# A change to a kernel

A Trainium2 kernel in raw Bass for eight cores. Each change is traced through the code before it is run; then its result is given, and at the end why.

## The inputs

From the reference program:

~~~python
kernel_name = 'mk_seq_postln_d1_jaxref_1024_c28d5e'
def setup_inputs(seed: int = 0):
    np.random.seed(seed)
    _w = jnp.asarray
    def _L0_attn_setup():
        import jax, jax.numpy as jnp
        import numpy as np
        DIM = 1024
        B, S = (4, 4096)
        key = jax.random.key(seed)
        ks = jax.random.split(key, 8)
        scale = 1.0 / np.sqrt(DIM)
        x = jax.random.normal(ks[0], (B, S, DIM), dtype=jnp.float32)
        Wk = jax.random.normal(ks[1], (DIM, DIM), dtype=jnp.float32) * scale
        Wv = jax.random.normal(ks[2], (DIM, DIM), dtype=jnp.float32) * scale
        Wr = jax.random.normal(ks[3], (DIM, DIM), dtype=jnp.float32) * scale
        Wo = jax.random.normal(ks[4], (DIM, DIM), dtype=jnp.float32) * scale
        time_decay = jax.random.normal(ks[5], (DIM,), dtype=jnp.float32) * 0.01 - 5.0
        time_first = jax.random.normal(ks[6], (DIM,), dtype=jnp.float32) * 0.01
        return {'x': x, 'Wk': Wk, 'Wv': Wv, 'Wr': Wr, 'Wo': Wo, 'time_decay': time_decay, 'time_first': time_first}
    _L0_attn_in = _L0_attn_setup()
    def _L0_ffn_setup():
        import jax, jax.numpy as jnp
        import numpy as np
        IN_F = 1024
        OUT_F = 1024
        N_EXPERTS = 8
        TOP_K = 2
        key = jax.random.key(seed)
        ks = jax.random.split(key, 5)
        scale_in = 1.0 / np.sqrt(IN_F)
        x = jax.random.normal(ks[0], (4, 2048, IN_F), dtype=jnp.float32)
        W_experts = jax.random.uniform(ks[1], (N_EXPERTS, OUT_F, IN_F), jnp.float32, -scale_in, scale_in)
        b_experts = jax.random.uniform(ks[2], (N_EXPERTS, OUT_F), jnp.float32, -scale_in, scale_in)
        W_router = jax.random.uniform(ks[3], (N_EXPERTS, IN_F), jnp.float32, -scale_in, scale_in)
        b_router = jax.random.uniform(ks[4], (N_EXPERTS,), jnp.float32, -scale_in, scale_in)
        return {'x': x, 'W_experts': W_experts, 'b_experts': b_experts, 'W_router': W_router, 'b_router': b_router}
    _L0_ffn_in = _L0_ffn_setup()
    _d = {
        "L0_attn_x": _L0_attn_in["x"],
        "L0_attn_Wk": _L0_attn_in["Wk"],
        "L0_attn_Wv": _L0_attn_in["Wv"],
        "L0_attn_Wr": _L0_attn_in["Wr"],
        "L0_attn_Wo": _L0_attn_in["Wo"],
        "L0_attn_time_decay": _L0_attn_in["time_decay"],
        "L0_attn_time_first": _L0_attn_in["time_first"],
        "L0_ffn_W_experts": _L0_ffn_in["W_experts"],
        "L0_ffn_b_experts": _L0_ffn_in["b_experts"],
        "L0_ffn_W_router": _L0_ffn_in["W_router"],
        "L0_ffn_b_router": _L0_ffn_in["b_router"],
    }
    _x0 = _d["L0_attn_x"]
    _d["L0_attn_x"] = jax.random.normal(jax.random.fold_in(jax.random.key(seed), 1), (8, 2048, 1024), dtype=_x0.dtype)
    del _x0
    return _d
~~~

## The kernel

This version passes the check below. Parts that the changes do not touch are left out, as marked.

~~~python
import numpy as np
import concourse.bass as bass
import concourse.mybir as mybir
from concourse.bass_utils import run_bass_kernel_spmd
from contextlib import ExitStack
F32 = mybir.dt.float32
BF16 = mybir.dt.bfloat16
I32 = mybir.dt.int32
AF = mybir.ActivationFunctionType
ALU = mybir.AluOpType
AX = mybir.AxisListType
T = 2048
D = 1024
DC = 8
NE = 8
NCH = 4
TT = 16
GT = (8, 5, 3)
G0 = (0, 8, 13)
EARLY = 9
NT = 39
REACH = (23, 33, NT)
TD = 11
TL = 3
EPS = 1e-5
W0 = 16512
SEQ = [(c, ec) for c in (0, 1) for ec in range(DC)] + [(2, ec) for ec in range(5)]
# ... lines 28 to 30 left out
POS = {unit: u for u, unit in enumerate(SEQ)}
def build_nc():
    nc = bass.Bass("TRN2", target_bir_lowering=False)
    xh = nc.dram_tensor("xh", [NCH, 4, 128, 1024], F32, kind="ExternalInput").ap()
    xt = nc.dram_tensor("xt", [T, D], F32, kind="ExternalInput").ap()
    wp = nc.dram_tensor("wp", [DC, 3, 128, 1024], F32, kind="ExternalInput").ap()
    wo = nc.dram_tensor("wo", [D, D], F32, kind="ExternalInput").ap()
    we = nc.dram_tensor("we", [NE, D, D], F32, kind="ExternalInput").ap()
    wrt = nc.dram_tensor("wrt", [128, DC * NE], F32, kind="ExternalInput").ap()
    brt = nc.dram_tensor("brt", [128, NE], F32, kind="ExternalInput").ap()
    bex = nc.dram_tensor("bex", [NE, D], F32, kind="ExternalInput").ap()
    td = nc.dram_tensor("td", [128, DC], F32, kind="ExternalInput").ap()
    tf = nc.dram_tensor("tf", [128, DC], F32, kind="ExternalInput").ap()
    out = nc.dram_tensor("out", [T, D], F32, kind="ExternalOutput").ap()
    xs_d = nc.dram_tensor("xs_d", [NT * 128, D], BF16).ap()
    ys_d = nc.dram_tensor("ys_d", [NT * 128, D], BF16).ap()
    with ExitStack() as outer:
        def osb(name, shape, dt=F32, st=outer):
            return st.enter_context(nc.sbuf_tensor(name, shape, dt))
        def sem(name):
            return outer.enter_context(nc.semaphore(name))
# ... lines 52 to 54 left out
        W = [osb(f"W{dc}", [128, NE * 1024], BF16) for dc in range(DC)]
# ... lines 56 to 127 left out
        psR = outer.enter_context(nc.psum_tensor("psR", [128, 512], F32))
        psY = outer.enter_context(nc.psum_tensor("psY", [128, 1024], F32))
        with ExitStack() as q1:
            psT = q1.enter_context(nc.psum_tensor("psT", [128, 1024], BF16))
        psB = outer.enter_context(nc.psum_tensor("psB", [128, 512], F32))
        with ExitStack() as q2:
            psP = [q2.enter_context(nc.psum_tensor(f"psP{i}", [128, 512], F32)) for i in range(4)]
        pr = [outer.enter_context(nc.psum_tensor(f"pr{i}", [128, 1024], F32)) for i in range(2)]
# ... lines 136 to 143 left out
        d_zero = sem("d_zero")
        d_sc = [sem(f"d_sc{g}") for g in range(3)]
        d_xs = [sem(f"d_xs{i}") for i in range(5)]
        d_ys = [sem(f"d_ys{i}") for i in range(3)]
# ... lines 148 to 155 left out
        pe_v, pe_k, pe_r = sem("pe_v"), sem("pe_k"), sem("pe_r")
        v_ev, kv_done, th_ev, attn_done = sem("v_ev"), sem("kv_done"), sem("th_ev"), sem("attn_done")
        dve_step, act_step = sem("dve_step"), sem("act_step")
        pe_y, y_done, ln_done, x1_done = sem("pe_y"), sem("y_done"), sem("ln_done"), sem("x1_done")
# ... lines 160 to 167 left out
        def xcol(c, dc):
            o = 7 * 1024 + dc % 2 * 512
            return W[c % 2 * 4 + dc // 2][:, o:o + 512]
        def group(i):
            return (i >= G0[1]) + (i >= G0[2])
        def obuf(i):
            return psY if i < 11 else pr[i % 2]
        def fbuf(j):
            return pr[j % 2] if j < 8 else ring[(j - 8) % 3]
        def wcol(ec, kind, dc):
            n = ec * 3 + kind
            o = (4 + n // 8) * 1024 + dc * 128
            return W[n % 8][:, o:o + 128]
        def dcol_of(i, k):
            o = ((i - TD) * 2 + k) * 128
            return X1[:, o:o + 128]
        block = outer.enter_context(nc.Block())
        @block.gpsimd
        def _(g):
            def xpiece(c, i, s):
                g.dma_start(out=W[c % 2 * 4 + i][:, 7 * 1024:8 * 1024], in_=xh[c, i, :, :]).then_inc(s, 16)
            def wblock(ec, kind):
                n = ec * 3 + kind
                o = (4 + n // 8) * 1024
                g.dma_start(out=W[n % 8][:, o:o + 1024], in_=wp[ec, kind, :, :]).then_inc(d_w[n], 16)
            def expert(e, dcs=range(DC)):
                for dc in dcs:
                    g.dma_start(out=W[dc][:, e * 1024:(e + 1) * 1024],
                                in_=we[e, dc * 128:(dc + 1) * 128, :]).then_inc(d_we[e], 16)
            xpiece(0, 0, d_x0[0])
            wblock(0, 0)
            for i in range(1, 4):
                xpiece(0, i, d_x0[i])
            wblock(0, 1)
            wblock(0, 2)
            g.iota(iota_c[:], [[1, 128]], base=0, channel_multiplier=-1)
            g.iota(eidx[:], [[1, NE]], base=-64, channel_multiplier=0, allow_small_or_imprecise_dtypes=True)
            g.iota(kthr[:, 0:16], [[1, 16]], base=1, channel_multiplier=0, allow_small_or_imprecise_dtypes=True)
            g.iota(kthr[:, 16:32], [[1, 16]], base=0, channel_multiplier=0, allow_small_or_imprecise_dtypes=True)
            g.iota(jidx[:], [[1, NT]], base=0, channel_multiplier=0,
                   allow_small_or_imprecise_dtypes=True).then_inc(iota_done, 1)
            for ec in range(1, DC):
                for kind in range(3):
                    wblock(ec, kind)
            for i in range(4):
                xpiece(1, i, d_x[1])
            g.dma_start(out=wob[:].rearrange("p (dc o) -> p dc o", dc=DC),
                        in_=wo.rearrange("(dc p) o -> p dc o", p=128)).then_inc(d_wo, 16)
            g.dma_start(out=wrt_sb[:], in_=wrt[:, :]).then_inc(d_wrt, 16)
            g.wait_ge(pe_r, 8)
            for i in range(4):
                xpiece(2, i, d_x[2])
            expert(0)
            expert(1)
            g.wait_ge(pe_r, 16)
            for i in range(4):
                xpiece(3, i, d_x[3])
            expert(2)
            expert(3, range(7))
            def scatter(tiles, s):
                for t in tiles:
                    for k in range(2):
                        g.indirect_dma_start(
                            out=xs_d,
                            out_offset=bass.IndirectOffsetOnAxis(ap=slot[:, k * TT + t:k * TT + t + 1], axis=0),
                            in_=X1[:, t * 1024:(t + 1) * 1024], in_offset=None).then_inc(s, 16)
            def over_block(n):
                g.wait_ge((pe_v, pe_k, pe_r)[n % 3], POS[3, n // 3] + 1)
                expert(4 + n // 8, (n % 8,))
            for n in range(9):
                over_block(n)
            g.wait_ge(pe_r, POS[2, 7] + 1)
            expert(7, range(4))
            g.wait_ge(d_zero, 16)
            expert(3, (7,))
            for n in range(9, 15):
                over_block(n)
            g.wait_ge(slot_done, 1)
            g.wait_ge(x1_done, GT[0])
            scatter(range(0, 2), d_sc[0])
            for n in range(15, 18):
                over_block(n)
            scatter(range(2, 4), d_sc[0])
            for n in range(18, 21):
                over_block(n)
            scatter(range(4, 6), d_sc[0])
            for n in range(21, 24):
                over_block(n)
            g.wait_ge(pe_r, 32)
            expert(7, range(4, 8))
            scatter(range(6, 8), d_sc[0])
            for grp in (1, 2):
                g.wait_ge(slot_done, grp + 1)
                g.wait_ge(x1_done, G0[grp] + GT[grp])
                scatter(range(G0[grp], G0[grp] + GT[grp]), d_sc[grp])
                if grp == 1:
                    g.wait_ge(pe_rt, TT)
                    g.dma_start(out=bexb[:], in_=bex[:, :]).then_inc(d_bex, 16)
            def gather(t, k, dst, s):
                g.indirect_dma_start(
                    out=dst[:], out_offset=None, in_=ys_d[0:REACH[group(t)] * 128, :],
                    in_offset=bass.IndirectOffsetOnAxis(ap=slot[:, k * TT + t:k * TT + t + 1], axis=0)
                ).then_inc(s, 16)
            def stored(grp):
                for i in range(3):
                    g.wait_ge(d_ys[i], 16 * len(range(i, REACH[grp], 3)))
            stored(0)
            for t in range(TT - TL):
                if t == G0[1]:
                    stored(1)
                if t == 2:
                    g.wait_ge(bia_done, TT)
                if t >= 3:
                    g.wait_ge(z_done, t - 2)
                gather(t, 0, g1b[t % 3], d_g1[t % 3])
                gather(t, 1, g2b[t % 3], d_g2[t % 3])
            stored(2)
            for t in range(TT - TL, TT):
                gather(t, 0, gt[t - TT + TL][0], d_gt[t - TT + TL])
                gather(t, 1, gt[t - TT + TL][1], d_gt[t - TT + TL])
        @block.tensor
        def _(t):
            te_reg = t.alloc_register("te_reg")
            def unit(u):
                c, ec = SEQ[u]
                for kind in range(3):
                    done = (pe_v, pe_k, pe_r)[kind]
                    n = 3 * u + kind
                    if c == 0:
                        t.wait_ge(d_w[ec * 3 + kind], 16)
                    if c and ec == 0 and kind == 0:
                        t.wait_ge(d_x[c], 64)
                    if n >= 4:
                        t.wait_ge((v_ev, kv_done, th_ev)[(n - 4) % 3], (n - 4) // 3 + 1)
                    for dc in range(DC):
                        if n == 0 and dc % 2 == 0:
                            t.wait_ge(d_x0[dc // 2], 16)
                        ins = t.matmul(psP[n % 4][:, :], wcol(ec, kind, dc), xcol(c, dc),
                                       start=(dc == 0), stop=(dc == DC - 1))
                    ins.then_inc(done, 1)
            def omm(i):
                c = i // 4
                ps = obuf(i)
                if i == 0:
                    t.wait_ge(d_wo, 16)
                if i == 11:
                    t.wait_ge(v_ev, 32)
                    t.wait_ge(kv_done, 32)
                    t.wait_ge(th_ev, 32)
                if 1 <= i <= 10:
                    t.wait_ge(y_done, i)
                if i >= 13:
                    t.wait_ge(y_done, i - 1)
                for dc in range(DC):
                    t.wait_ge(attn_done, POS[c, dc] + 1)
                    for h in range(2):
                        ins = t.matmul(ps[:, h * 512:(h + 1) * 512],
                                       X1[:, i * 1024 + dc * 128:i * 1024 + (dc + 1) * 128],
                                       wob[:, dc * 1024 + h * 512:dc * 1024 + (h + 1) * 512],
                                       start=(dc == 0), stop=(dc == DC - 1))
                ins.then_inc(pe_y, 1)
            def otr(i):
                t.wait_ge(x1_done, i + 1)
                if i == 0:
                    t.wait_ge(consts_done, 1)
                else:
                    t.wait_ge(x1T_ev, i)
                for dc in range(DC):
                    ins = t.transpose(psT[:, dc * 128:(dc + 1) * 128],
                                      X1[:, i * 1024 + dc * 128:i * 1024 + (dc + 1) * 128], ident[:])
                ins.then_inc(pe_tp, 1)
            def ort(i):
                t.wait_ge(x1T_ev, i + 1)
                if i == 0:
                    t.wait_ge(d_wrt, 16)
                if i == 8:
                    t.wait_ge(slot_done, 1)
                if i == G0[2]:
                    t.wait_ge(lg_done, 2)
                for dc in range(DC):
                    ins = t.matmul(psR[:, i * 8:(i + 1) * 8], x1T[:, dc * 128:(dc + 1) * 128],
                                   wrt_sb[:, dc * 8:(dc + 1) * 8], start=(dc == 0), stop=(dc == DC - 1))
                ins.then_inc(pe_rt, 1)
            def rank(grp):
                nt = GT[grp]
                n, o = nt * 8, 128
                t.wait_ge(sel_done, grp + 1)
                if grp:
                    t.wait_ge(slot_done, grp)
                ps = psY if grp else psR
                if grp == 1:
                    t.wait_ge(y_done, 11)
                t.matmul(ps[:, o:o + n], low_q[:], selb[:, 0:n], start=True, stop=False)
                t.matmul(ps[:, o:o + n], sum_q[:], incb[:, 0:n], start=False, stop=True)
                t.matmul(ps[:, 256:264], sum_q[:], bass.AP(incb, nt - 1, [[64, 128], [nt, 8]]),
                         start=True, stop=True).then_inc(pe_rank, 1)
            def fmm(j):
# ... lines 365 to 382 left out
                for dc in range(DC):
                    if j < 3 and dc == 4:
                        ort(13 + j)
                    if j < 2 and dc == 4:
                        otr(14 + j)
                    if j == 4 and dc == 4:
                        rank(2)
                    if 11 <= j < 15 and dc == 4:
                        bias(2 * j - 22)
# ... lines 392 to 399 left out
                    for dc in range(DC):
                        t.free_register(t.to_reg(v * 2 + (W0 + dc * 16384)))
                    t.free_register(t.to_reg(v * 2))
                t.free_register(t.to_reg(col + 512))
                t.free_register(t.to_reg(col))
            def gtr(b):
                t.wait_ge(gate_done, (1, 3)[b])
                if b == 0:
                    t.wait_ge(x1T_ev, TT)
                else:
                    t.wait_ge(bia_done, 8)
                for k in range(8):
                    i = b * 8 + k
                    grp = group(i)
                    nt = GT[grp]
                    src = bass.AP(gd[grp], i - G0[grp], [[gd[grp].shape[1], 128], [nt, 8]])
                    ins = t.transpose(psT[0:8, k * 128:(k + 1) * 128], src, ident[:])
                ins.then_inc(pe_gt, 1)
            def bias(i):
                t.wait_ge(gT_ev, i // 8 + 1)
                if i == 0:
                    t.wait_ge(d_bex, 16)
                    t.wait_ge(slot_done, 3)
                else:
                    t.wait_ge(bia_done, i)
                for h, ps in ((0, psB), (1, psR)):
                    ins = t.matmul(ps[:, :], gT[:, i % 8 * 128:(i % 8 + 1) * 128], bexb[:, h * 512:(h + 1) * 512],
                                   start=True, stop=True)
                ins.then_inc(pe_bia, 1)
            def total(i):
                n = i - TD
                t.wait_ge(bia_done, TT)
                if n < 3:
                    t.wait_ge(yb_ev, NT - 2 + n)
                else:
                    t.wait_ge(o_done, i - 2)
                for h in range(2):
                    hs = slice(h * 512, (h + 1) * 512)
                    t.matmul(fbuf(NT + n)[:, hs], ident[:], X1[:, i * 1024 + h * 512:i * 1024 + (h + 1) * 512],
                             start=True, stop=False)
            def add(i):
                n = i - TD
                t.wait_ge(dg_done, n + 1)
                if i < TT - TL:
                    t.wait_ge(d_g1[i % 3], 16 * (i // 3 + 1))
                    t.wait_ge(d_g2[i % 3], 16 * (i // 3 + 1))
                    got = (g1b[i % 3], g2b[i % 3])
                else:
                    t.wait_ge(d_gt[i - TT + TL], 32)
                    got = gt[i - TT + TL]
                for k in range(2):
                    for h in range(2):
                        hs = slice(h * 512, (h + 1) * 512)
                        ins = t.matmul(fbuf(NT + n)[:, hs], dcol_of(i, k), got[k][:, hs], start=False, stop=(k == 1))
                ins.then_inc(pe_sum, 1)
            for u in range(24):
                unit(u)
                if u in (10, 12, 14, 16):
                    i = u // 2 - 5
                    if i >= 2:
                        ort(i - 2)
                    if i:
                        otr(i - 1)
                    omm(i)
                if u == 17:
                    ort(2)
                    omm(4)
                    otr(3)
                if u in (19, 21, 23):
                    i = u // 2 - 4
                    ort(i - 2)
                    otr(i - 1)
                    omm(i)
            unit(24)
            ort(6)
            otr(7)
            unit(25)
            ort(7)
            unit(26)
            unit(27)
            omm(8)
            unit(28)
            rank(0)
            unit(29)
            otr(8)
            omm(9)
            unit(30)
            ort(8)
            unit(31)
            otr(9)
            omm(10)
            ort(9)
            omm(11)
            otr(10)
            omm(12)
            ort(10)
            otr(11)
            omm(13)
            ort(11)
            otr(12)
            omm(14)
            ort(12)
            otr(13)
            omm(15)
            t.wait_ge(y_done, 11)
            for k in range(16):
                t.matmul(psY[:, 0:512], ident[:], wob[:, 0:512], start=True, stop=True)
            for j in range(NT):
                fmm(j)
                if j == 0:
                    rank(1)
                if j == 5:
                    gtr(0)
                if 11 <= j < 15:
                    bias(2 * j - 21)
                if j == 15:
                    gtr(1)
                if 17 <= j < 21:
                    bias(2 * j - 25)
            for i in range(TD, TD + 3):
                total(i)
            add(TD)
            add(TD + 1)
            for k in range(28):
                t.matmul(psB[:, :], ident[:], X1[:, TD * 1024:TD * 1024 + 512], start=True, stop=True)
            add(TD + 2)
            for i in range(TD + 3, TT):
                total(i)
                add(i)
        @block.vector
        def _(v):
            nstep = 0
            def step(ins):
                nonlocal nstep
                nstep += 1
                ins.then_inc(dve_step, 1)
                v.wait_ge(dve_step, nstep)
            def ts(o, i, s1, op0, s2=None, op1=None):
                if op1 is None:
                    return v.tensor_scalar(out=o, in0=i, scalar1=s1, scalar2=None, op0=op0)
                return v.tensor_scalar(out=o, in0=i, scalar1=s1, scalar2=s2, op0=op0, op1=op1)
            def tt(o, a, b, op):
                return v.tensor_tensor(out=o, in0=a, in1=b, op=op)
            def unit(u):
                c, ec = SEQ[u]
                b = u % 2
                v.wait_ge(v_ev, u + 1)
                v.wait_ge(pe_k, u + 1)
                if u:
                    v.wait_ge(attn_done, u)
                tt(kv[:], psP[(3 * u + 1) % 4][:, :], vb[b][:], ALU.mult).then_inc(kv_done, 1)
                if c == 0:
                    v.memset(st[:, 0:1], 0.0)
                else:
                    v.tensor_copy(out=st[:, 0:1], in_=carry[:, ec:ec + 1])
                v.wait_ge(kv_done, u + 1)
                step(v.tensor_tensor_scan(out=st[:, 1:513], data0=bass.AP(dcol, ec, [[DC, 128], [0, 512]]),
                                          data1=kv[:], initial=0.0 if c == 0 else carry[:, ec:ec + 1],
                                          op0=ALU.mult, op1=ALU.add))
                if c < NCH - 1:
                    v.tensor_copy(out=carry[:, ec:ec + 1], in_=st[:, 512:513])
                step(v.scalar_tensor_tensor(out=kv[:], in0=kv[:], scalar=eucol[:, ec:ec + 1],
                                            in1=st[:, 0:512], op0=ALU.mult, op1=ALU.add))
                v.wait_ge(th_ev, u + 1)
                v.scalar_tensor_tensor(
                    out=bass.AP(X1, c * 4096 + ec * 128, [[TT * 1024, 128], [1024, 4], [1, 128]]),
                    in0=th[b][:].rearrange("p (i t) -> p i t", i=4), scalar=1.0,
                    in1=kv[:].rearrange("p (i t) -> p i t", i=4),
                    op0=ALU.add, op1=ALU.mult).then_inc(attn_done, 1)
            def moments(src, k, mv, neg, done):
                b = k % 2
                v.bn_stats(out=bns[:, b * 12:b * 12 + 6], in_=src[:, 0:512])
                step(v.bn_stats(out=bns[:, b * 12 + 6:b * 12 + 12], in_=src[:, 512:1024]))
                step(v.bn_aggr(out=mv[:, 2 * k:2 * k + 2], in_=bns[:, b * 12:b * 12 + 12]))
                ts(neg[:, k:k + 1], mv[:, 2 * k:2 * k + 1], -1.0, ALU.mult).then_inc(done, 1)
            def norm(i):
                ps = obuf(i)
                y = xr[i % 3]
                v.wait_ge(pe_y, i + 1)
                v.wait_ge(d_xr[i % 3], 16 * (i // 3 + 1))
                tt(y[:], ps[:, :], y[:], ALU.add).then_inc(y_done, 1)
                v.wait_ge(y_done, i + 1)
                moments(y, i, mv1, neg1, ln_done)
            def views(grp):
                nt = GT[grp]
                def et(buf, o=0):
                    return bass.AP(buf, o, [[buf.shape[1], 128], [nt, 8], [1, nt]])
                def te_(buf, o=0):
                    return bass.AP(buf, o, [[buf.shape[1], 128], [1, nt], [nt, 8]])
                def per_tile(buf):
                    return bass.AP(buf, G0[grp], [[buf.shape[1], 128], [0, 8], [1, nt]])
                def per_exp(buf, o=0):
                    return bass.AP(buf, o, [[buf.shape[1], 128], [1, 8], [0, nt]])
                return nt, et, te_, per_tile, per_exp
            def pairs(grp, src):
                nt = GT[grp]
                n = nt * 8
                both = bass.AP(rf, G0[grp], [[2 * TT, 128], [TT, 2], [1, nt]])
                step(tt(rcc[:, 0:2 * n].rearrange("p (k n) -> p k n", k=2),
                        oh[grp][:].rearrange("p (k n) -> p k n", k=2),
                        bass.AP(src, 0, [[src.shape[1], 128], [0, 2], [1, n]]), ALU.mult))
                step(v.reduce_sum(out=both, in_=bass.AP(rcc, 0, [[128, 128], [n, 2], [1, nt], [nt, 8]]), axis=AX.X))
                return both
            def top2(grp):
                nt, et, te_, per_tile, per_exp = views(grp)
                t0 = G0[grp]
                own = slice(t0, t0 + nt)
                n = nt * 8
                o = oh[grp]
                v.wait_ge(pe_rt, t0 + nt)
                tt(et(lg[grp]), bass.AP(psR, t0 * 8, [[512, 128], [1, 8], [8, nt]]), per_exp(brt_sb),
                   ALU.add).then_inc(lg_done, 1)
                v.wait_ge(lg_done, grp + 1)
                for k, src, m in ((0, lg[grp], mx1), (1, rcb, mx2)):
                    if k:
                        step(v.scalar_tensor_tensor(out=rcb[:, 0:n], in0=o[:, 0:n], scalar=-1e30,
                                                    in1=lg[grp][:, 0:n], op0=ALU.mult, op1=ALU.add))
                    step(v.reduce_max(out=m[:, own], in_=te_(src), axis=AX.X))
                    step(tt(et(rca), et(src), per_tile(m), ALU.is_equal))
                    step(tt(et(rca), et(rca), per_exp(eidx), ALU.mult))
                    step(v.tensor_reduce(out=rf[:, own], in_=te_(rca), axis=AX.X, op=ALU.min))
                    step(tt(et(o, k * n), et(rca), per_tile(rf), ALU.is_equal))
                step(tt(selb[:, 0:n], o[:, 0:n], o[:, n:2 * n], ALU.add))
                v.tensor_tensor_scan(out=incb[:, 0:n], data0=seg[grp][:, 0:n], data1=selb[:, 0:n],
                                     initial=0.0, op0=ALU.mult, op1=ALU.add).then_inc(sel_done, 1)
            def slots(grp):
                nt, et, te_, per_tile, per_exp = views(grp)
                n = nt * 8
                here = slice(grp * 8, grp * 8 + 8)
                new = slice(8 + grp * 8, 16 + grp * 8)
                v.wait_ge(pe_rank, grp + 1)
                ps = psY if grp else psR
                rk = bass.AP(ps, 128, [[ps.shape[1], 128], [nt, 8], [1, nt]])
                if grp == 0:
                    v.wait_ge(attn_done, 29)
                    cmp3 = cmpA[:, 0:256].rearrange("p (e k) -> p e k", e=8)
                    step(tt(cmp3, bass.AP(psR, 256, [[512, 128], [1, 8], [0, 32]]),
                            bass.AP(kthr, 0, [[32, 128], [0, 8], [1, 32]]), ALU.is_ge))
                    step(v.reduce_sum(out=nfull[:], in_=cmp3[:, :, 0:16], axis=AX.X))
                    step(v.reduce_sum(out=ceil[:, 0:8], in_=cmp3[:, :, 16:32], axis=AX.X))
                    v.tensor_copy(out=segs[:, 0:8], in_=nfull[:])
                    step(tt(segs[:, 8:16], ceil[:, 0:8], nfull[:], ALU.subtract))
                    step(v.tensor_tensor_scan(out=cend[:, 0:16], data0=one32[:, 0:16], data1=segs[:, 0:16],
                                              initial=0.0, op0=ALU.mult, op1=ALU.add))
                    step(tt(cbeg[:, 0:16], cend[:, 0:16], segs[:, 0:16], ALU.subtract))
                    step(tt(tsm[:], cbeg[:, 8:16], nfull[:], ALU.subtract))
                    step(tt(delt[:, 0:8], tsm[:], cbeg[:, 0:8], ALU.subtract))
                    step(tt(et(rcb), rk, per_exp(nfull), ALU.is_ge))
                    step(tt(et(rcb), et(rcb), per_exp(delt), ALU.mult))
                    step(tt(et(rca), rk, per_exp(cbeg), ALU.add))
                    step(tt(rca[:, 0:n], rca[:, 0:n], rcb[:, 0:n], ALU.add))
                else:
                    last = slice(grp * 8 - 8, grp * 8)
                    step(tt(cnts[:, here], ps[:, 256:264], cnts[:, last], ALU.add))
                    cmp3 = cmpB[:, 0:128].rearrange("p (e k) -> p e k", e=8)
                    step(tt(cmp3, bass.AP(cnts, grp * 8, [[3 * NE, 128], [1, 8], [0, 16]]),
                            bass.AP(kthr, 16, [[32, 128], [0, 8], [1, 16]]), ALU.is_ge))
                    step(v.reduce_sum(out=ceil[:, here], in_=cmp3, axis=AX.X))
                    step(tt(segs[:, new], ceil[:, here], ceil[:, last], ALU.subtract))
                    step(v.tensor_tensor_scan(out=cend[:, new], data0=one32[:, 0:8], data1=segs[:, new],
                                              initial=cend[:, 7 + grp * 8:8 + grp * 8], op0=ALU.mult, op1=ALU.add))
                    step(tt(cbeg[:, new], cend[:, new], segs[:, new], ALU.subtract))
                    step(tt(delt[:, here], cbeg[:, new], ceil[:, last], ALU.subtract))
                    step(tt(delt[:, here], delt[:, here], tsm[:], ALU.subtract))
                    if grp == 2:
                        step(tt(delt[:, here], delt[:, here], delt[:, last], ALU.subtract))
                    step(tt(et(rcd), rk, per_exp(cnts, grp * 8 - 8), ALU.add))
                    step(tt(et(rca), et(rcd), per_exp(tsm), ALU.add))
                    for b in range(grp):
                        step(tt(et(rcb), et(rcd), per_exp(ceil, b * 8), ALU.is_ge))
                        step(tt(et(rcb), et(rcb), per_exp(delt, b * 8 + 8), ALU.mult))
                        step(tt(rca[:, 0:n], rca[:, 0:n], rcb[:, 0:n], ALU.add))
                both = pairs(grp, rca)
                if grp == 0:
                    v.tensor_copy(out=cnts[:, 0:8], in_=psR[:, 256:264])
                ts(bass.AP(slot, G0[grp], [[2 * TT, 128], [TT, 2], [1, nt]]), both, 128.0,
                   ALU.mult).then_inc(slot_done, 1)
            def experts(j0, j1, ns):
                js = slice(j0, j1)
                nj = j1 - j0
                cmpb = cmpA if j0 == 0 else cmpB
                cj = bass.AP(cmpb, 0, [[cmpb.shape[1], 1], [ns, nj], [1, ns]])
                step(tt(cj, bass.AP(jidx, j0, [[NT, 1], [1, nj], [0, ns]]),
                        bass.AP(cend, 0, [[32, 1], [0, nj], [1, ns]]), ALU.is_ge))
                step(v.reduce_sum(out=tec[:, js], in_=cj, axis=AX.X))
                step(ts(tec[:, js], tec[:, js], ns - 1.0, ALU.min))
                for k in range(ns - 8, 0, -8):
                    step(ts(teh[:, js], tec[:, js], float(k), ALU.is_ge, -8.0, ALU.mult))
                    step(tt(tec[:, js], tec[:, js], teh[:, js], ALU.add))
                ts(te[:, js], tec[:, js], 1024.0, ALU.mult).then_inc(te_done, 1)
            def below(grp):
                nt, et, te_, per_tile, per_exp = views(grp)
                tt(et(rca), et(lg[grp]), per_tile(mx1), ALU.subtract).then_inc(dl_done, 1)
            def gates(grp):
                nt, et, te_, per_tile, per_exp = views(grp)
                own = slice(G0[grp], G0[grp] + nt)
                n = nt * 8
                v.wait_ge(ex_done, grp + 1)
                step(v.reduce_sum(out=den[:, own], in_=te_(rcb), axis=AX.X))
                step(v.reciprocal(out=den[:, own], in_=den[:, own]))
                step(tt(et(rcb), et(rcb), per_tile(den), ALU.mult))
                both = pairs(grp, rcb)
                v.tensor_copy(out=bass.AP(gate, G0[grp], [[2 * TT, 128], [TT, 2], [1, nt]]), in_=both)
                tt(gd[grp][:, 0:n], rcc[:, 0:n], rcc[:, n:2 * n], ALU.add).then_inc(gate_done, 1)
            def bias(i):
                v.wait_ge(pe_bia, i + 1)
                if i in G0:
                    grp = G0.index(i)
                    v.wait_ge(d_sc[grp], 32 * GT[grp])
                for h, ps in ((0, psB), (1, psR)):
                    o = i * 1024 + h * 512
                    ins = tt(X1[:, o:o + 512], ps[:, :], X1[:, o:o + 512], ALU.add)
                ins.then_inc(bia_done, 1)
            def combine(i):
                zi = z[i % 3]
                if i >= 3:
                    v.wait_ge(d_out[i % 3], 16 * (i // 3))
                if i == 0:
                    v.wait_ge(bia_done, TT)
                v.wait_ge(d_g1[i % 3], 16 * (i // 3 + 1))
                v.scalar_tensor_tensor(out=zi[:], in0=g1b[i % 3][:], scalar=gate[:, i:i + 1],
                                       in1=X1[:, i * 1024:(i + 1) * 1024],
                                       op0=ALU.mult, op1=ALU.add).then_inc(z1_done, 1)
                v.wait_ge(z1_done, i + 1)
                v.wait_ge(d_g2[i % 3], 16 * (i // 3 + 1))
                v.scalar_tensor_tensor(out=zi[:], in0=g2b[i % 3][:], scalar=gate[:, TT + i:TT + i + 1], in1=zi[:],
                                       op0=ALU.mult, op1=ALU.add).then_inc(z_done, 1)
                v.wait_ge(z_done, i + 1)
                moments(zi, i, mv2, neg2, ln2_done)
            def diagonals(i):
                for k in range(2):
                    ins = ts(dcol_of(i, k), ident[:], gate[:, k * TT + i:k * TT + i + 1], ALU.mult)
                ins.then_inc(dg_done, 1)
            v.memset(sum_q[:], 1.0 / 128)
            v.memset(one32[:], 1.0)
            v.memset(eps[:], EPS)
            for g in range(3):
                v.memset(seg[g][:], 1.0)
            v.memset(W[7][:, 3 * 1024:4 * 1024], 0.0).then_inc(zero_done, 1)
            step(v.memset(carry[:], 0.0))
            for g in range(3):
                v.memset(bass.AP(seg[g], 0, [[seg[g].shape[1], 128], [GT[g], 8]]), 0.0)
            v.wait_ge(iota_done, 1)
            ts(kthr[:, 16:32], kthr[:, 16:32], 1.0 / 128, ALU.add)
            ts(ident[:], iota_c[:], 0.0, ALU.is_equal)
            ts(low_q[:], iota_c[:], 0.0, ALU.is_le, -1.0 / 128, ALU.mult).then_inc(consts_done, 1)
            v.wait_ge(decay_done, 1)
            for u in range(32):
                if u == POS[3, 0]:
                    v.wait_ge(d_small, 48)
                unit(u)
                if u in (10, 12, 14, 16):
                    norm(u // 2 - 5)
                if u in (17, 19, 21, 23):
                    norm(u // 2 - 4)
                if u == 26:
                    top2(0)
                if u == 27:
                    norm(8)
                if u == 28:
                    slots(0)
                if u == 29:
                    norm(9)
                    experts(0, EARLY, 8)
                    below(0)
                if u == 30:
                    gates(0)
            for i in range(10, 15):
                norm(i)
            top2(1)
            norm(15)
            slots(1)
            top2(2)
            slots(2)
            experts(EARLY, NT, 32)
            for grp in (1, 2):
                below(grp)
                gates(grp)
            for i in range(TT):
                bias(i)
            for i in range(TD):
                combine(i)
                if i == 3:
                    for k in range(TD, TT):
                        diagonals(k)
            for i in range(TD, TT):
                v.wait_ge(pe_sum, i - TD + 1)
                moments(fbuf(NT + i - TD), i, mv2, neg2, ln2_done)
        @block.scalar
        def _(s):
            nstep = 0
            def step(ins):
                nonlocal nstep
                nstep += 1
                ins.then_inc(act_step, 1)
                s.wait_ge(act_step, nstep)
            s.preload_act_table_set("exp_and_others")
            s.wait_ge(d_small, 48)
            s.activation(out=lam[:], in_=td_sb[:], func=AF.Exp).then_inc(lam_done, 1)
            s.wait_ge(lam_done, 1)
            s.activation(out=dcol[:], in_=lam[:], func=AF.Exp, scale=-1.0)
            s.activation(out=eucol[:], in_=tf_sb[:], func=AF.Exp).then_inc(decay_done, 1)
            s.wait_ge(consts_done, 1)
            def vcopy(u):
                s.wait_ge(pe_v, u + 1)
                if u >= 2:
                    s.wait_ge(kv_done, u - 1)
                s.activation(out=vb[u % 2][:], in_=psP[3 * u % 4][:, :], func=AF.Copy,
                             scale=0.5).then_inc(v_ev, 1)
            def rgate(u):
                s.wait_ge(pe_r, u + 1)
                if u >= 2:
                    s.wait_ge(attn_done, u - 1)
                s.activation(out=th[u % 2][:], in_=psP[(3 * u + 2) % 4][:, :], func=AF.Tanh,
                             scale=0.5).then_inc(th_ev, 1)
            def scale_shift(i, mv, neg, rs, nm, lc):
                step(s.activation(out=lnv[:, lc + i:lc + i + 1], in_=mv[:, 2 * i + 1:2 * i + 2], func=AF.Ln, bias=eps[:, 0:1]))
                step(s.activation(out=rs[:, i:i + 1], in_=lnv[:, lc + i:lc + i + 1], func=AF.Exp, scale=-0.5))
                step(s.activation(out=nm[:, i:i + 1], in_=neg[:, i:i + 1], func=AF.Identity, scale=rs[:, i:i + 1]))
            def apply(i):
                s.wait_ge(ln_done, i + 1)
                scale_shift(i, mv1, neg1, rs1, nm1, 0)
                s.activation(out=X1[:, i * 1024:(i + 1) * 1024], in_=xr[i % 3][:], func=AF.Identity,
                             scale=rs1[:, i:i + 1], bias=nm1[:, i:i + 1]).then_inc(x1_done, 1)
                if i + 3 < TT:
                    s.wait_ge(x1_done, i + 1)
                    s.dma_start(out=xr[i % 3][:], in_=xt[(i + 3) * 128:(i + 4) * 128, :]).then_inc(d_xr[i % 3], 16)
            def x1t(i):
                s.wait_ge(pe_tp, i + 1)
                if i:
                    s.wait_ge(pe_rt, i)
                s.copy(out=x1T[:], in_=psT[:, :]).then_inc(x1T_ev, 1)
            def ysb(j):
                s.wait_ge(pe_fm, j + 1)
                if j == 0:
                    s.wait_ge(x1_done, TT)
                if j >= 3:
                    s.wait_ge(d_ys[j % 3], 16 * (j // 3))
                s.copy(out=yb[j % 3][:], in_=fbuf(j)[:, :]).then_inc(yb_ev, 1)
            def store(i):
                s.wait_ge(o_done, i + 1)
                s.dma_start(out=out[i * 128:(i + 1) * 128, :], in_=z[i % 3][:]).then_inc(d_out[i % 3], 16)
            def final(i):
                s.wait_ge(ln2_done, i + 1)
                scale_shift(i, mv2, neg2, rs2, nm2, TT)
                dst = z[i % 3] if i < TD else zt[i - TD]
                src = z[i % 3] if i < TD else fbuf(NT + i - TD)
                s.activation(out=dst[:], in_=src[:, :], func=AF.Identity,
                             scale=rs2[:, i:i + 1], bias=nm2[:, i:i + 1]).then_inc(o_done, 1)
                if i < TD:
                    store(i)
            def ex(grp):
                n = GT[grp] * 8
                s.wait_ge(dl_done, grp + 1)
                s.activation(out=rcb[:, 0:n], in_=rca[:, 0:n], func=AF.Exp).then_inc(ex_done, 1)
            def gtc(b):
                s.wait_ge(pe_gt, b + 1)
                s.copy(out=gT[:], in_=psT[0:8, :]).then_inc(gT_ev, 1)
            def applied(i):
                s.preload_act_table_set("natural_log_exp_and_others")
                apply(i)
                s.preload_act_table_set("exp_and_others")
            for u in range(32):
                vcopy(u)
                if u in (13, 15, 17):
                    x1t(u // 2 - 6)
                if u in (18, 20, 22, 24):
                    x1t(u // 2 - 6)
                if u in (11, 13, 15, 17):
                    applied(u // 2 - 5)
                if u in (18, 20, 22, 24):
                    applied(u // 2 - 5)
                if u == 25:
                    x1t(7)
                if u == 30:
                    x1t(8)
                if u in (28, 30):
                    applied(u // 2 - 6)
                if u == 30:
                    ex(0)
                rgate(u)
            s.preload_act_table_set("natural_log_exp_and_others")
            x1t(9)
            for i in range(10, 14):
                apply(i)
                x1t(i)
            apply(14)
            apply(15)
            x1t(14)
            x1t(15)
            nf = 0
            for j in range(NT):
                ysb(j)
                if j in (6, 7):
                    ex(j - 5)
                if j in (5, 15):
                    gtc((j - 5) // 10)
                if j in (27, 28, 30, 31, 32, 34, 35, 36, 38):
                    final(nf)
                    nf += 1
            for i in range(nf, TT):
                final(i)
        @block.sync
        def _(sy):
            sy.dma_start(out=td_sb[:], in_=td[:, :]).then_inc(d_small, 16)
            sy.dma_start(out=tf_sb[:], in_=tf[:, :]).then_inc(d_small, 16)
            sy.dma_start(out=brt_sb[:], in_=brt[:, :]).then_inc(d_small, 16)
            sy.wait_ge(pe_r, 7)
            for i in range(3):
                sy.dma_start(out=xr[i][:], in_=xt[i * 128:(i + 1) * 128, :]).then_inc(d_xr[i], 16)
            sy.wait_ge(pe_r, 10)
            sy.wait_ge(zero_done, 1)
            sy.dma_start(out=xs_d[EARLY * 128:NT * 128, :].rearrange("(j p) d -> p j d", p=128),
                         in_=bass.AP(W[7], 3 * 1024, [[NE * 1024, 128], [0, NT - EARLY], [1, 1024]])
                         ).then_inc(d_zero, 16)
            def load(j):
                if j == 0:
                    sy.wait_ge(attn_done, 32)
                    sy.wait_ge(d_sc[0], 32 * GT[0])
                if j == EARLY:
                    sy.wait_ge(d_sc[1], 32 * GT[1])
                    sy.wait_ge(d_sc[2], 32 * GT[2])
                if j >= 5:
                    sy.wait_ge(pe_fm, j - 4)
                sy.dma_start_transpose(out=xsT[j % 5][:].rearrange("p (dc n) -> p dc n", dc=DC),
                                       in_=xs_d[j * 128:(j + 1) * 128, :]).then_inc(d_xs[j % 5], 16)
            for j in range(5):
                load(j)
# ... lines 928 to 939 left out
_NC_CACHE = None
def kernel(L0_attn_x, L0_attn_Wk, L0_attn_Wv, L0_attn_Wr, L0_attn_Wo,
# ... lines 942 to 944 left out
    B = L0_attn_x.shape[0]
    assert L0_attn_x.shape == (8, T, D)
    def blocks(w):
        return np.asarray(w, np.float32).reshape(DC, 128, DC, 128).transpose(0, 3, 2, 1).reshape(DC, 128, 1024)
# ... lines 949 to 967 left out
    if _NC_CACHE is None:
        _NC_CACHE = build_nc()
# ... lines 970 to 973 left out
~~~

## The check

Each version is built for the chip and then run in the instruction-level simulator with its race detector on. The run must end, and the outputs must be finite and agree with the reference within bounds. A version can fail by a data race, a semaphore race, a deadlock, NaN or inf, wrong values, a read of memory that it has not written, or a refusal by the build. The simulator fills memory that was never written with NaN and refuses most reads of bytes that still belong to an earlier tile.

## Change 1, to the kernel above

~~~diff
--- before.py
+++ after.py
@@ -240,22 +240,19 @@
             expert(7, range(4))
             g.wait_ge(d_zero, 16)
             expert(3, (7,))
-            for n in range(9, 15):
-                over_block(n)
             g.wait_ge(slot_done, 1)
             g.wait_ge(x1_done, GT[0])
-            scatter(range(0, 2), d_sc[0])
-            for n in range(15, 18):
-                over_block(n)
-            scatter(range(2, 4), d_sc[0])
-            for n in range(18, 21):
+            scatter(range(0, 4), d_sc[0])
+            for n in range(9, 12):
                 over_block(n)
             scatter(range(4, 6), d_sc[0])
-            for n in range(21, 24):
+            for n in range(12, 15):
+                over_block(n)
+            scatter(range(6, 8), d_sc[0])
+            for n in range(15, 24):
                 over_block(n)
             g.wait_ge(pe_r, 32)
             expert(7, range(4, 8))
-            scatter(range(6, 8), d_sc[0])
             for grp in (1, 2):
                 g.wait_ge(slot_done, grp + 1)
                 g.wait_ge(x1_done, G0[grp] + GT[grp])
@@ -452,7 +449,7 @@
                         hs = slice(h * 512, (h + 1) * 512)
                         ins = t.matmul(fbuf(NT + n)[:, hs], dcol_of(i, k), got[k][:, hs], start=False, stop=(k == 1))
                 ins.then_inc(pe_sum, 1)
-            for u in range(24):
+            for u in range(26):
                 unit(u)
                 if u in (10, 12, 14, 16):
                     i = u // 2 - 5
@@ -461,25 +458,22 @@
                     if i:
                         otr(i - 1)
                     omm(i)
-                if u == 17:
-                    ort(2)
-                    omm(4)
-                    otr(3)
-                if u in (19, 21, 23):
-                    i = u // 2 - 4
-                    ort(i - 2)
-                    otr(i - 1)
-                    omm(i)
-            unit(24)
-            ort(6)
-            otr(7)
-            unit(25)
-            ort(7)
+                if u in (17, 18, 19, 20):
+                    ort(u - 15)
+                    omm(u - 13)
+                    otr(u - 14)
+                if u == 21:
+                    ort(6)
+                if u == 22:
+                    otr(7)
+                if u == 23:
+                    ort(7)
+                if u == 25:
+                    rank(0)
             unit(26)
             unit(27)
             omm(8)
             unit(28)
-            rank(0)
             unit(29)
             otr(8)
             omm(9)
@@ -631,7 +625,7 @@
                 ps = psY if grp else psR
                 rk = bass.AP(ps, 128, [[ps.shape[1], 128], [nt, 8], [1, nt]])
                 if grp == 0:
-                    v.wait_ge(attn_done, 29)
+                    v.wait_ge(attn_done, 27)
                     cmp3 = cmpA[:, 0:256].rearrange("p (e k) -> p e k", e=8)
                     step(tt(cmp3, bass.AP(psR, 256, [[512, 128], [1, 8], [0, 32]]),
                             bass.AP(kthr, 0, [[32, 128], [0, 8], [1, 32]]), ALU.is_ge))
@@ -750,14 +744,14 @@
                 unit(u)
                 if u in (10, 12, 14, 16):
                     norm(u // 2 - 5)
-                if u in (17, 19, 21, 23):
-                    norm(u // 2 - 4)
+                if u in (17, 18, 19, 20):
+                    norm(u - 13)
+                if u == 24:
+                    top2(0)
                 if u == 26:
-                    top2(0)
+                    slots(0)
                 if u == 27:
                     norm(8)
-                if u == 28:
-                    slots(0)
                 if u == 29:
                     norm(9)
                     experts(0, EARLY, 8)
@@ -863,13 +857,13 @@
                 vcopy(u)
                 if u in (13, 15, 17):
                     x1t(u // 2 - 6)
-                if u in (18, 20, 22, 24):
-                    x1t(u // 2 - 6)
+                if u in (18, 19, 20, 21):
+                    x1t(u - 15)
                 if u in (11, 13, 15, 17):
                     applied(u // 2 - 5)
-                if u in (18, 20, 22, 24):
-                    applied(u // 2 - 5)
-                if u == 25:
+                if u in (18, 19, 20, 21):
+                    applied(u - 14)
+                if u == 23:
                     x1t(7)
                 if u == 30:
                     x1t(8)
~~~

### Trace

1. The hunks in order.
 - Pool: the group-0 scatters become four tiles, two, two, each behind fewer weight loads. `over_block(9..23)` now follows `g.wait_ge(slot_done, 1)`. Touches `slot`, X1 tiles 0-7, `xs_d`, W, `d_sc[0]`, `d_we`.
 - PE: the loop runs to 26. Tiles 4-7 go at u=17,18,19,20, `ort(6)` at 21, `otr(7)` at 22, `ort(7)` at 23, `rank(0)` after unit 25. Touches psY, psT, psR and their semaphores.
 - DVE: `attn_done` threshold 29 becomes 27. `norm(4..7)` move to u=17..20, `top2(0)` to 24, `slots(0)` to 26.
 - ACT: `x1t(3..6)` and `applied(4..7)` move to u=18..21, `x1t(7)` to 23.

2. Do the new indices still cover every tile once? PE: `ort(u - 15)` gives 2,3,4,5; `omm(u - 13)` gives 4,5,6,7; `otr(u - 14)` gives 3,4,5,6; then ort 6, otr 7, ort 7. DVE: `norm(u - 13)` gives 4..7. ACT: `x1t(u - 15)` gives 3..6, `applied(u - 14)` gives 4..7, then x1t 7. Each list ascends, as the cumulative counts require. `rank(0)` occurs once.

3. Can the compressed pipeline deadlock? Unit u on PE needs, by `(n - 4)`, `th_ev >= u-1`, `v_ev >= u` and `kv_done >= u`.
 - u=17: `ort(2)` needs x1T_ev 3 from ACT's `x1t(2)`, placed after `vcopy(17)`; its pe_tp 3 and pe_rt 2 came at PE u=16. `omm(4)` needs y_done 4 from `norm(3)` after DVE unit 16. `otr(3)` needs x1_done 4 from `applied(3)` at ACT u=17, which needs only that norm.
 - u=18: PE unit 18 needs kv_done 18, which DVE issues inside unit 17 before its th_ev wait. `ort(3)` needs `x1t(3)` after `vcopy(18)`; PE unit 18 has already supplied pe_v 19. `omm(5)` needs `norm(4)`, after DVE unit 17. That unit needs th_ev 18 from `rgate(17)`, queued behind `applied(3)`, already supplied. `otr(4)` needs `applied(4)` at ACT 18.
 - u=20: `norm(6)` follows DVE unit 19, which needs `rgate(19)` behind `applied(5)`, which needs `norm(5)` after unit 18. `omm(7)` waits y_done 7 and `otr(6)` waits `applied(6)`. No step points forward.
 - u=21..23: `x1t(6)` at ACT 21 has pe_tp 7 from PE 20 and pe_rt 6 from `ort(5)`. `applied(7)` needs `norm(7)` after DVE unit 20, with pe_y 8 from PE 20. `otr(7)` at 22 sees x1_done 8 and x1T_ev 7. `x1t(7)` at ACT 23 precedes `ort(7)`.
 The chain always points to an earlier slot.

4. Is each residual tile loaded in time? `norm(6)` waits `d_xr[0] >= 48`: the initial load, apply(0)'s and apply(3)'s. apply(3) is at ACT 17. `norm(7)` needs apply(4)'s load, issued at ACT 18, and DVE reaches it after unit 20. Each reload follows `s.wait_ge(x1_done, i + 1)`, so xr is not overwritten while ACT reads it.

5. Are psY, psT and x1T still single-owner? `omm(5)` waits y_done 5, after `norm(4)` has read psY. `otr(i)` waits x1T_ev i, so psT has been evicted. `x1t(i)` waits pe_rt i, so `ort(i-1)` has read x1T. These waits sit inside the helpers and moved with them.
 PE output to X1? None: `apply(i)` overwrites X1 tile i only after ln_done i+1, downstream of pe_y i+1, when omm(i) has read it. Attention units above 16 write tiles 8-15.

6. Does the early routing race in psR? `top2(0)` at u=24 waits pe_rt 8, given by `ort(7)` at PE u=23. `rank(0)` after unit 25 waits sel_done 1, later than the DVE read of logits, which raised lg_done. The Trainium skill's PSUM page says two engines must not touch one bank and quadrant together, so the next PE writer of psR matters: `ort(8)`, after unit 30, with `t.wait_ge(slot_done, 1)`. The psR reads in `slots(0)`, including the copy into `cnts`, precede that increment on the in-order DVE queue; the last instruction's increment follows them. Closed.
 In the rank group, `start=True` clears flags only; the logits have been consumed, and the second group starts after the first has finished.

7. Can rank and slots stall each other? `rank(0)` blocks PE between units 25 and 26. `top2(0)` needs DVE unit 24: pe_k 25 and th_ev 25, both from work before unit 25 ended. Unit 26 on PE needs kv_done 26 from DVE unit 25, which follows top2. `slots(0)` after DVE unit 26 needs pe_rank 1, long issued. ACT `vcopy(26)` needs kv_done 25. No cycle.

8. Are the operands of `top2(0)` ready at u=24? `brt_sb` comes with d_small 48. The explicit DVE wait is at `POS[3, 0]`, whose value sits in left-out lines. ACT waits d_small 48 before the instruction chain ending in decay_done, and DVE waits decay_done before unit 0, so the load is ordered either way. `eidx` follows iota_done; `ident`, `low_q`, `sum_q` are set at the start. PE's consts_done wait in `otr(0)` covers low_q and the earlier DVE writes.

9. Is threshold 27 too low for `cmpA`? After unit 26, `attn_done` 27 is that unit's own last increment, as 29 was for unit 28. Whatever DVE scratch of the attention loop it protects is drained through the newest unit. The following unit's writes come after stepped reads of cmp3. The addresses of `cmpA`, `rca`, `selb` are in left-out lines; an overlap with something another engine uses at units 24-28 cannot be checked.

10. Do `slots` results survive until use? `rca` and `rcb` are rewritten by `below(0)` and ACT's `ex(0)` at unit 29/30, after dl_done; those lines are unchanged. `cend` is read by `experts(0, EARLY, 8)` at u=29, still after slots.

11. Pool order: can waiting for slot_done first hang it? Everything slot_done needs is fed by already issued Pool loads: xpiece(3) and wo were issued earlier. No attention unit needs `over_block(9..23)`, which load expert weights. The `pe_r >= 32` wait is reached after scatters and needs no Pool product.

12. Scatter safety: `slot_done >= 1` and `x1_done >= 8` precede all eight tiles. `d_zero` is waited earlier, so the zero fill cannot land on a scatter. DMA readers of X1 finish before `bias(i)` through `d_sc[grp]`, total 32*8. The load of xsT waits the same 256. Is each weight overwrite still guarded? `over_block(n)` keeps its own pe_v/pe_k/pe_r wait and `expert(7, range(4, 8))` keeps pe_r 32. Counts of d_we are unchanged.

13. No wait was dropped, no cycle was found, and the riskiest new access is `rank(0)` and `slots(0)` on psR two or three units earlier; `ort(8)`'s slot_done wait and `rank`'s sel_done wait close it. What remains is a possible overlap in unseen allocations. The forecast is a pass.

Verdict before the run: it passes the check (chance of passing: 86 in 100).

### Result

The version passed the check. It also gave the right result on a Trainium2 chip.

## Why change 1 passed

A near version deadlocked:

~~~text
DeadlockException: Deadlock detected!
simulate(): machine quiescent with 5 timeline(s) still parked — deadlock:
  Core 0: DVE waits for an instruction of its own.
  Core 0: DVE is stuck at I-4927 (EventSemaphore, just before kernel.py:536): attn_done (Sem182) is 27 and must be >= 29. DVE I-4970 (TensorScalarPtr, kernel.py:558) would add 1, but comes 43 instructions after this wait, on the same engine; 4 more instructions would add to it.
[cut]
~~~

From that version to this one:

~~~diff
--- before.py
+++ after.py
@@ -626,5 +626,5 @@
                 rk = bass.AP(ps, 128, [[ps.shape[1], 128], [nt, 8], [1, nt]])
                 if grp == 0:
-                    v.wait_ge(attn_done, 29)
+                    v.wait_ge(attn_done, 27)
                     cmp3 = cmpA[:, 0:256].rearrange("p (e k) -> p e k", e=8)
                     step(tt(cmp3, bass.AP(psR, 256, [[512, 128], [1, 8], [0, 32]]),
~~~

The easiest place to break is a wait that the vector engine meets on its own counter. Each DVE `unit(u)` ends with `.then_inc(attn_done, 1)`, so `attn_done` can be at most u + 1 when a helper called after `unit(u)` starts.

`slots(0)` is called at `u == 26`, after 27 units, so `v.wait_ge(attn_done, 27)` asks only for increments already issued ahead of it. In the kernel before the change, the call stood at `u == 28` and 29 was equally exact.

The near version differs only in keeping 29. Its message says `attn_done` is 27 and must be at least 29. The next increment comes 43 instructions later on the same engine, with four more after it. Those five are units 27 to 31. DVE takes its queue in order, as the Trainium skill's PSUM page states (strict FIFO), so it cannot reach them past the wait.

The deciding rule, from the code and the message, is that an engine must not wait for a count that only its own later instructions supply.

The early use of psR also holds: `rank(0)` waits for `sel_done`, and the next PE writer, `ort(8)`, waits for `slot_done`, which `slots(0)` raises last.

The trace in hindsight. Step 9 decided it: `attn_done` 27 is unit 26's own last increment, as 29 was unit 28's. The recount agrees, at u + 1 in both cases. The step put this as a question about scratch in `cmpA`, while step 7's search for a cycle around `slots(0)` did not list the wait; the near run shows that a stall was the sharper danger. Step 13 named psR as the riskiest access instead, and its closing lines are right.

Step 9 left open an overlap of `cmpA`, `rca` or `selb` in left-out allocations; the passing run reported no race there. Step 8 met the unprinted value of `POS[3, 0]`, but closed through `decay_done`.

To carry over. When a helper moves to an earlier loop trip on the same engine, recount each wait in it on a semaphore that only this engine raises: the threshold must not exceed the increments issued ahead of that wait at its new place.
